# A change to a kernel

A Trainium2 kernel in raw Bass. Each change is traced through the code before it is run; then its result is given, and at the end why.

## The inputs

From the reference program:

~~~python
kernel_name = 'mk_seq_postln_d2_jaxref_r4_8e2c39'
~~~

The reference program's inputs, by name, type and shape:

~~~text
L0_attn_x: float32 [4, 1024, 256]
L0_attn_Wq: float32 [256, 256]
L0_attn_Wk: float32 [256, 256]
L0_attn_Wv: float32 [256, 256]
L0_attn_Wo: float32 [256, 256]
L0_ffn_w_gate: int32 [768, 256]
L0_ffn_w_up: int32 [768, 256]
L0_ffn_w_down: int32 [256, 768]
L1_attn_Wq: float32 [256, 256]
L1_attn_Wk: float32 [256, 256]
L1_attn_Wv: float32 [256, 256]
L1_attn_Wo: float32 [256, 256]
L1_attn_lambda_q1: float32 [16]
L1_attn_lambda_k1: float32 [16]
L1_attn_lambda_q2: float32 [16]
L1_attn_lambda_k2: float32 [16]
L1_attn_ln_w: float32 [32]
L1_attn_ln_b: float32 [32]
L1_ffn_wqkv: float32 [2, 256, 1536]
L1_ffn_q_scale: float32 [2, 64]
L1_ffn_k_scale: float32 [2, 64]
L1_ffn_wo: float32 [2, 512, 256]
L1_ffn_ln_g: float32 [2, 256]
L1_ffn_ln_b: float32 [2, 256]
L1_ffn_w1: float32 [2, 256, 1364]
L1_ffn_b1: float32 [2, 1364]
L1_ffn_w2: float32 [2, 682, 256]
L1_ffn_b2: float32 [2, 256]
~~~

## The kernel

This version passes the check below. Parts that the changes do not touch are left out, as marked.

~~~python
import numpy as np
from collections import Counter
from contextlib import ExitStack
import concourse.bass as bass
from concourse import mybir
F32 = mybir.dt.float32
F32R = mybir.dt.float32r
I32 = mybir.dt.int32
ALU = mybir.AluOpType
ACT = mybir.ActivationFunctionType
AX = mybir.AxisListType
LAMBDA_INIT = 0.8 - 0.6 * float(np.exp(-0.3 * 12))
# ... lines 13 to 19 stand in the diff
             rms=67)
FILL = (5, 16, 19, 29)
class Plan:
    def __init__(self):
        self.steps, self.total, self.value = [], Counter(), {}
        self.slot, self.room = {}, {}
    def add(self, kind, *i, **marks):
        for eng, n in marks.items():
            self.value[eng, kind, i] = (self.total[eng], self.total[eng] + n)
            self.total[eng] += n
        self.steps.append((kind, i))
    def land(self, name, n, kind, *i):
        self.total[name] += 16 * n
        self.value["dma", kind, i] = (name, self.total[name])
    def take(self, ring, kind, *i):
        self.slot[kind, i], self.room[kind, i] = ring.idle.pop(0)
    def use(self, ring, by, kind, *i, **marks):
        self.take(ring, kind, *i)
        self.add(kind, *i, **marks)
        ring.give(self.slot[kind, i], (by, kind, *i))
class Ring:
    def __init__(self, slots, *after):
        self.idle = [(s, after) for s in slots]
    def give(self, slot, *after):
        self.idle.append((slot, after))
    def drop(self, slot):
        return self.idle.pop([s for s, _ in self.idle].index(slot))
# ... lines 47 to 49 left out
    def wait_ge(self, sem, value):
        if value > self.seen.get(sem.name, 0):
            self.e.wait_ge(sem, value)
            self.seen[sem.name] = value
def pipeline(gens, depth, gap=1, side=()):
    waiting, active, n = list(gens), [], 0
    while waiting or active:
        if waiting and len(active) < depth and n >= gap or not active:
            active.append(waiting.pop(0))
            n = 0
        n += 1
        for g in list(active):
            if next(g, "end") == "end":
                active.remove(g)
        for g in side:
            next(g, None)
    for g in side:
        for _ in g:
            pass
def raw32(ap):
    return ap.bitcast(F32)
def products(e, o, parts, first=True):
    n = 0
    for lh, ll, rh, rl in parts:
        for l, r in ((lh, rh), (lh, rl), (ll, rh)):
            n += 1
            ins = e.matmul(o, l, r, start=first and n == 1, stop=n == 3 * len(parts), skip_group_check=True)
    return ins
def build(nc, A, out):
    with ExitStack() as ctx:
        def sem(name):
            return ctx.enter_context(nc.semaphore(name))
        def sbin(c, name, shape, dt=F32):
            return c.enter_context(nc.sbuf_tensor(name, shape, dt))
# ... lines 84 to 94 left out
        shared = sbin(ctx, "shared", [128, 8 * S], F32R)
        tables = sbin(ctx, "tables", [128, 2 * S])
        scl = sbin(ctx, "scl", [128, 2, 2, 64])
# ... lines 98 to 104 stand in the diff
                with ExitStack() as c:
                    a_raw = [sbin(c, f"a_raw{i}", [128, 1024])[:, :] for i in range(2)]
                    a_wkv, a_wq, a_at = [shared[:, a:b].rearrange("p (a b n) -> p a b n", a=2, b=2)
                                         for a, b in ((4 * S, 6 * S), (6 * S, 7 * S), (7 * S, 8 * S))]
                    a_xb = [shared[:, 2 * S * i:2 * S * i + 2 * S].rearrange("p (a b n) -> p a b n", a=2, b=2)
# ... lines 110 to 132 left out
            with ExitStack() as c:
                c_lnw = sbin(c, "c_lnw", [128, 32])
                c_lnb = sbin(c, "c_lnb", [128, 32])
                c_lv = sbin(c, "c_lv", [128, 4, 16])
                c_lt = sbin(c, "c_lt", [128, 2, 16])
# ... lines 138 to 143 stand in the diff
                c_at = [sbin(c, f"c_at{i}", [128, 2, 256], F32R) for i in range(2)]
                c_oo = [sbin(c, f"c_o{i}", [128, 8, 256]) for i in (1, 0)][::-1]
                c_xb = [sbin(c, f"c_xb{i}", [128, 2, 2, 512], F32R) for i in range(2)]
                c_parts = [shared[:, 4 * S * i:4 * S * i + 4 * S].rearrange("p (a b n) -> p a b n", a=2, b=2)
                           for i in range(2)]
                c_qst = [sbin(c, f"c_qst{i}", [128, 2, S], F32R) for i in range(2)]
                c_kst = [sbin(c, f"c_kst{i}", [128, 2, S], F32R) for i in range(2)]
# ... lines 151 to 153 left out
                c_mm = [sbin(c, f"c_mm{i}", [128, 8]) for i in range(2)]
                c_mr = [sbin(c, f"c_mr{i}", [8, 2, 128], F32R) for i in range(3)]
# ... lines 156 to 189 left out
        P = Plan()
        slot, room = P.slot, P.room
# ... lines 192 to 211 left out
        def plan_a():
# ... lines 213 to 266 left out
            for w, n in (("wg", "w_gate"), ("wu", "w_up"), ("wd", "w_down")):
                for k in range(2):
                    ks = slice(k, k + 1) if n != "w_down" else slice(3 * k, 3 * k + 3)
# ... lines 270 to 272 left out
        def plan_b():
            raws = Ring(range(2))
            bank = Ring(range(8))
            def block(bk):
# ... lines 277 to 294 left out
                P.add("b_down", bk, 5, pe=1)
                for k in range(2):
                    P.add("b_add", bk, k, dve=1)
                    bank.give(slot["b_acc", (bk, k)], ("dve", "b_add", bk, k))
                P.add("n_st", "b", bk, dve=8, pool=2)
# ... lines 300 to 318 stand in the diff
                    yield
# ... lines 320 to 350 stand in the diff
                            count[0] += 1
                            while late and late[0][-1] <= count[0]:
                                rows()
# ... lines 354 to 378 stand in the diff
                        post.append(finish_head(n, sh))
                    yield 1
            def finish_head(n, sh):
                yield
                yield
                b, s16 = n // 4, 4 * (n % 4) + sh
# ... lines 385 to 432 left out
            def prepare():
                P.land("tabs", 1, "d_tabs", 0)
                P.add("d_tabs", 0)
                for i in range(6):
                    j, k = (2, 0, 1)[i // 2], i % 2
                    js = slice(512 * j, 512 * j + 512)
# ... lines 439 to 449 left out
                    P.add("w_out", key, pool=2)
                    tmps.give(s, ("pool", "w_out", key))
                    yield
                P.add("d_scl", 0, pool=6)
            normed, done_tiles = set(), set()
# ... lines 455 to 467 stand in the diff
            for _ in range(LEAD):
                next(ahead)
                advance(back)
            after = {s: a for s, a in sbank.idle}
            sbank.idle = [q for q in sbank.idle if q[0] < 2]
            wide.idle = [(k, after[4 + 2 * k] + after[5 + 2 * k]) for k in range(2)]
            for sh in range(4):
                stack(1, sh)
            P.add("c_lam", dve=6, act=1)
            for k, later in enumerate(weigh()):
# ... lines 478 to 493 stand in the diff
                        advance(back)
            P.add("d_begin")
            spare = Ring(range(4, 8), *[(e, "d_begin") for e in ("pe", "act", "dve", "pool")])
            bank.idle = list(spare.idle)
# ... lines 498 to 513 left out
        def plan_d(tail, spare):
# ... lines 515 to 536 left out
            def fetch_qkv(l, j, *after):
                js = slice(512 * j, 512 * j + 512)
# ... lines 539 to 760 left out
        sems = {"pe": sem("tensor_done"), "act": sem("scalar_done"), "dve": sem("vector_done"), "pool": sem("gpsimd_done")}
        for name in sorted({v[0] for (eng, *_), v in P.value.items() if eng == "dma"}):
            sems[name] = sem("landed_" + name)
        PE, SC, VE, GP = sems["pe"], sems["act"], sems["dve"], sems["pool"]
        ends = {}
        count = Counter()
# ... lines 767 to 773 left out
        def of(eng, kind, i, part=None):
            assert kind in kinds or eng == "dma", kind
            if kind in ends:
                return sems[eng], ends[kind][eng]
            if eng == "dma":
                name, v = P.value[eng, kind, i]
                return sems[name], v
            lo, hi = P.value.get((eng, kind, i), (0, 0))
            return sems[eng], hi if part is None else lo + part
        def pe(kind, *i):
            return of("pe", kind, i)
        def act(kind, *i, part=None):
            return of("act", kind, i, part)
        def dve(kind, *i, part=None):
            return of("dve", kind, i, part)
        def pool(kind, *i, part=None):
            return of("pool", kind, i, part)
        def dma(kind, *i):
            return of("dma", kind, i)
        def freed(kind, *i):
            return [of(eng, k, tuple(j)) for eng, k, *j in room[kind, i]]
        def bank_of(kind, *i):
            return banks[slot[kind, i]]
# ... lines 797 to 812 left out
        def turned(e, pairs):
            for o, v in pairs:
                ins = e.transpose(o, v, ident[0:v.shape[0], 0:v.shape[0]])
            return ins
        def tensor(e):
# ... lines 818 to 925 left out
            def b_side(kind, wt, bk, j):
                xb, js = b_xb[bk % 2], slice(128 * j, 128 * j + 128)
# ... lines 928 to 937 left out
            def b_down(bk, j):
# ... lines 939 to 944 left out
                for i in range(4):
                    o = bank_of("b_acc", bk, i // 2)[:, 256 * (i % 2):256 * (i % 2) + 256]
                    for n, (l, r) in enumerate(((0, 0), (0, 1), (1, 0))):
                        ins = e.matmul(o, hp[:, l, 128 * i:128 * i + 128], wd[:, r, j, :],
                                       start=j == 0 and i % 2 == 0 and n == 0, stop=j == 5 and n == 2, skip_group_check=True)
                ins.then_inc(PE, 1)
            def c_x(b, nb, k):
# ... lines 952 to 954 left out
                rows_in("c_x", bank_of("c_x", b, nb, k), range(8 * b + 4 * nb, 8 * b + 4 * nb + 4), k).then_inc(PE, 1)
            def c_val(b, nb, i):
                xb, c0 = c_xb[nb], slice(128 * i, 128 * i + 128)
                w.wait_ge(*pool("w_out", ("v", 1)))
                w.wait_ge(*dve("c_x", b, nb, 1))
                for s in freed("c_val", b, nb, i):
                    w.wait_ge(*s)
# ... lines 962 to 975 stand in the diff
                for s in freed("c_max", n, sh, qt, h):
                    w.wait_ge(*s)
                e.matmul(bank_of("c_max", n, sh, qt, h), c_qst[i][p0:p0 + 48, sh // 2, 128 * qt:128 * qt + 128],
                         c_kst[i][p0:p0 + 48, sh // 2, 512 * h:512 * h + 512],
                         start=True, stop=True, skip_group_check=True).then_inc(PE, 1)
            def c_row(n, sh):
# ... lines 982 to 1000 stand in the diff
                w.wait_ge(*dve("c_val", b, 1, 3))
                w.wait_ge(*act("c_s", n, sh, kt))
                if kt == 0:
                    for s in freed("c_pv", n, sh):
                        w.wait_ge(*s)
                for h in range(2):
                    ins = e.matmul(pv[64 * h:64 * h + 64, :], c_v[b % 2][:, kt, 33 * hd:33 * hd + 64],
                                   p[:, 512 * h:512 * h + 512], start=kt == 0, stop=kt == 7, skip_group_check=True)
                ins.then_inc(PE, 1)
# ... lines 1010 to 1036 left out
            def qkv(l, win, j, p):
                cs, js = slice(128 * (win % 4), 128 * (win % 4) + 128), slice(512 * j, 512 * j + 512)
# ... lines 1039 to 1076 left out
            def d_w(l, win, hq):
# ... lines 1078 to 1084 left out
                for h in range(2):
                    hb = 2 * hq + h
                    for n, vv in enumerate((old, now)):
                        for r, pt in enumerate(both):
                            ins = e.matmul(ob[64 * r:64 * r + 64, 128 * hb:128 * hb + 128],
# ... lines 1090 to 1107 left out
            def f_side(kind, a, l, bk, j):
                m = HT if j < 5 else 112
                js = slice(HT * j, HT * j + m)
# ... lines 1111 to 1119 left out
            def f_a(l, bk, j):
                f_side("f_a", 0, l, bk, j).then_inc(PE, 1)
            def f_down(l, bk, j):
                kk, hp = HT if j < 5 else 113, d_hp[slot["f_hp", (l, bk, j)]]
                w.wait_ge(*pool("w_out", ("w2", l, j, 0)))
# ... lines 1125 to 1129 left out
                for i in range(4):
                    o = bank_of("f_acc", l, bk, i // 2)[:, 256 * (i % 2):256 * (i % 2) + 256]
                    for n, (l_, r) in enumerate(((0, 0), (0, 1), (1, 0))):
                        ins = e.matmul(o, hp[0:kk, l_, 128 * i:128 * i + 128], d_w2[0:kk, r, j, :],
                                       start=j == 0 and i % 2 == 0 and n == 0, stop=j == 5 and n == 2, skip_group_check=True)
# ... lines 1135 to 1141 stand in the diff
            for kind, i in P.steps:
                if kind in parts:
                    parts[kind](*i)
        def scalar(e):
            w = Once(e)
            def b_begin():
                for eng in ("pe", "dve", "pool"):
                    w.wait_ge(*of(eng, "b_begin", ()))
            def c_begin():
                for eng in ("pe", "dve", "pool"):
                    w.wait_ge(*of(eng, "c_begin", ()))
            def d_begin():
                for eng in ("pe", "dve", "pool"):
                    w.wait_ge(*of(eng, "d_begin", ()))
            def w_out(key):
# ... lines 1157 to 1194 left out
            def b_hp_(bk, j):
                n = 6 * bk + j
                w.wait_ge(*pe("b_down", *divmod(n - 3, 6)))
# ... lines 1198 to 1210 stand in the diff
                for kst in c_kst:
                    for p in (32, 96):
                        src = tables[p:p + 32, :].rearrange("p (a n) -> p a n", a=2)
                        e.activation(kst[p:p + 32, :, :], src, ACT.Copy, scale=0.0, bias=1.0).then_inc(SC, 1)
            def c_lam():
# ... lines 1216 to 1227 stand in the diff
                e.activation(c_pv[:, :], bank_of("c_pv", n, sh), ACT.Copy).then_inc(SC, 1)
            def c_ot(b, q):
# ... lines 1230 to 1232 left out
            def d_x(l, bk, k):
                if bk or l:
                    w.wait_ge(*pe("d_qk", *((l, 4 * bk - 1) if bk else (0, NT - 1)), 1))
                if k == 1:
                    w.wait_ge(*dve("d_x", l, bk, 1, part=1))
# ... lines 1238 to 1292 left out
        def vector(e):
# ... lines 1294 to 1404 left out
            def b_u(bk, j):
# ... lines 1406 to 1409 left out
                e.tensor_tensor(b_h[n % 3][:, :], bank_of("b_u", bk, j), b_g[n % 3][:, :], ALU.mult).then_inc(VE, 1)
            def b_add(bk, k):
                xs = x[:, 4 * bk + 2 * k:4 * bk + 2 * k + 2, :]
                w.wait_ge(*pe("b_down", bk, 5))
                e.tensor_tensor(xs, xs, bank_of("b_acc", bk, k).rearrange("p (t d) -> p t d", t=2), ALU.add).then_inc(VE, 1)
            def c_x(b, nb, k):
                w.wait_ge(*act("c_x", b, nb, k))
                e.tensor_tensor(c_xb[nb][:, 1, k, :], bank_of("c_x", b, nb, k), raw32(c_xb[nb][:, 0, k, :]),
                                ALU.subtract).then_inc(VE, 1)
            def c_val(b, nb, i):
                vv = c_v[b % 2][:, 4 * nb + i, 0:264].rearrange("p (h d) -> p h d", h=8)[:, :, 0:32]
                w.wait_ge(*pool("c_tabs"))
                if b >= 2:
# ... lines 1423 to 1454 stand in the diff
                w.wait_ge(*pe("c_row", n, sh))
                e.tensor_copy(row[:, 0, :], p).then_inc(VE, 1)
                w.wait_ge(*dve("c_row", n, sh, part=1))
                e.tensor_tensor(row[:, 1, :], p, raw32(row[:, 0, :]), ALU.subtract).then_inc(VE, 1)
            def c_lam():
                w.wait_ge(*dma("c_lnwb"))
                w.wait_ge(*dma("c_lams"))
                e.tensor_scalar(c_lnw[:, :], c_lnw[:, :], 1.0 - LAMBDA_INIT, None, ALU.mult).then_inc(VE, 1)
                e.tensor_scalar(c_lnb[:, :], c_lnb[:, :], 1.0 - LAMBDA_INIT, None, ALU.mult).then_inc(VE, 1)
                e.tensor_tensor(c_lt[:, 0, :], c_lv[:, 0, :], c_lv[:, 1, :], ALU.mult).then_inc(VE, 1)
                e.tensor_tensor(c_lt[:, 1, :], c_lv[:, 2, :], c_lv[:, 3, :], ALU.mult).then_inc(VE, 1)
                w.wait_ge(*dve("c_lam", part=4))
                e.tensor_reduce(c_ls[:, 0:2], c_lt[:, :, :], AX.X, ALU.add).then_inc(VE, 1)
                w.wait_ge(*act("c_lam"))
# ... lines 1469 to 1475 stand in the diff
                w.wait_ge(*pe("c_ft", n, sh))
                e.reciprocal(rq, pq[:, :, :, 32]).then_inc(VE, 1)
                w.wait_ge(*dve("c_ft", n, sh, part=1))
                if s16 % 2 == 0:
                    dst = c_oo[b % 2][:, :, 32 * hd:32 * hd + 32].rearrange("p (h q) c -> p h q c", h=2)
                    w.wait_ge(*pe("c_ot", b - 2, 7))
                else:
                    for s in freed("c_odd", n, sh):
                        w.wait_ge(*s)
                    e.tensor_scalar(r[:, :], r[:, :], c_ls[:, 5:6], None, ALU.mult).then_inc(VE, 1)
                    w.wait_ge(*dve("c_ft", n, sh, part=2))
                    dst = c_t[slot["c_odd", (n, sh)]][:, 0, 0:256].rearrange("p (h q c) -> p h q c", h=2, q=4)
                e.tensor_tensor(dst[:, 0], pq[:, 0, :, 0:32], rb[:, 0], ALU.mult)
                e.tensor_tensor(dst[:, 1], pq[:, 1, :, 0:32], rb[:, 1], ALU.mult).then_inc(VE, 1)
            def c_n1(b, u):
                o = c_oo[b % 2][:, :, 64 * u:64 * u + 64]
                tmp = c_t[slot["c_n1", (b, u)]]
# ... lines 1493 to 1496 left out
            def c_n2(b, u):
                tmp, rm = c_t[slot["c_n1", (b, u)]], c_rm[u % 2]
# ... lines 1499 to 1628 left out
        def gpsimd(e):
# ... lines 1630 to 1639 left out
            def w_out(key):
# ... lines 1641 to 1670 left out
            def a_sum(ch):
# ... lines 1672 to 1674 left out
                for s in room["a_st", (ch + 1,)]:
                    w.wait_ge(*of(s[0], s[1], tuple(s[2:])))
                e.tensor_tensor(a_st[slot["a_st", (ch + 1,)]][:, :, :, :], a_st[slot["a_st", (ch,)]][:, :, :, :],
                                a_tm[ch % 2][:, :, :, :], ALU.add).then_inc(GP, 1)
            def b_hp_(bk, j):
                n = 6 * bk + j
                w.wait_ge(*act("b_hp", bk, j))
                e.tensor_tensor(b_hp[n % 3][:, 1, :], b_h[n % 3][:, :], raw32(b_hp[n % 3][:, 0, :]), ALU.subtract).then_inc(GP, 1)
            def c_tabs():
# ... lines 1684 to 1705 stand in the diff
            def c_ft(n, sh):
                b, s16 = n // 4, 4 * (n % 4) + sh
                if s16 % 2:
                    hd = s16 // 2
                    dst = c_oo[b % 2][:, :, 32 * hd:32 * hd + 32].rearrange("p (h q) c -> p h q c", h=2)
# ... lines 1711 to 1713 left out
                    e.tensor_tensor(dst[:, 1], dst[:, 1], tq[:, 1], ALU.add).then_inc(GP, 1)
# ... lines 1715 to 1771 left out
        def sync(e):
# ... lines 1773 to 1789 left out
            def w_in(key):
                v, hi, lo, src, scale, by, after = weights[key]
                landed = sems[P.value["dma", "w_in", (key,)][0]]
                for s in freed("w_in", key):
                    w.wait_ge(*s)
                for r, s in src:
                    e.dma_start(v[r] if scale is None else v[r].bitcast(I32), s).then_inc(landed, 16)
            def a_const():
                e.dma_start(a_cm[:, :], A["c_causal"]).then_inc(sems["consts"], 16)
                e.dma_start(a_bm[:, :], A["c_heads"]).then_inc(sems["consts"], 16)
                e.dma_start(a_hm[:, :], A["c_pair"]).then_inc(sems["consts"], 16)
            def c_tabs():
                e.dma_start(cos, A["c_rope_cos"]).then_inc(sems["tabs"], 16)
                e.dma_start(sin, A["c_rope_sin"]).then_inc(sems["tabs"], 16)
                for i, n in enumerate(("q1", "k1", "q2", "k2")):
                    e.dma_start(c_lv[:, i, :], A["L1_attn_lambda_" + n].partition_broadcast(128)).then_inc(sems["lams"], 16)
                e.dma_start(c_lnw[:, :], A["L1_attn_ln_w"].partition_broadcast(128)).then_inc(sems["lnwb"], 16)
# ... lines 1807 to 1825 stand in the diff
                if n >= 2:
                    w.wait_ge(*pe("c_s", n - 2, sh, 7))
# ... lines 1828 to 1839 stand in the diff
                    w.wait_ge(*x_by(0, t))
                e.dma_start(keep[:, 4 * i:4 * i + 4, :], x[:, 4 * i:4 * i + 4, :]).then_inc(sems[f"x{i}"], 16)
            def d_const():
                e.dma_start(d_mask[:, :, :], A["c_masks"]).then_inc(sems["consts"], 16)
                e.dma_start(d_b1[:, :, :], A["L1_ffn_b1"].rearrange("l p n -> p l n")).then_inc(sems["consts"], 16)
                for l in range(2):
                    e.dma_start(d_lg[:, l], A["L1_ffn_ln"][l]).then_inc(sems["consts"], 16)
            def d_hs_(l, win):
                s = slot["d_hs", (l, win)]
                hs, landed = d_hs[s], sems[f"hs{s}"]
# ... lines 1850 to 1883 left out
def constants():
    f4 = np.float32
    p = np.arange(128)
    c = {"c_ident": np.eye(128, dtype=f4), "c_causal": (p[:, None] <= p[None, :]).astype(f4),
# ... lines 1888 to 1897 stand in the diff
    fr = t[:, None] * inv[None, :]
    base = ((hi + f4(0.4 * 64)) / f4(1.4 * 64)).astype(f4)
    sc = np.power(base[None, :], ((t - f4(S // 2)) / f4(64.0))[:, None]).astype(f4)
    two = lambda a: np.concatenate([a, a], axis=-1)
    cos, sin, sc = two(np.cos(fr)), np.concatenate([-np.sin(fr), np.sin(fr)], axis=-1), two(sc)
# ... lines 1903 to 1909 left out
def kernel(**inputs):
# ... lines 1911 to 1913 left out
    I = {k: np.asarray(v) for k, v in inputs.items()}
    rows = lambda w: w.reshape(w.shape[0] // 128, 128, w.shape[1]).transpose(1, 0, 2)
    a = {"L0_attn_x": I["L0_attn_x"]}
    a["L0_attn_Wq"] = rows(I["L0_attn_Wq"].T)
    a["L0_attn_Wkv"] = rows(np.concatenate([I["L0_attn_Wk"].T, I["L0_attn_Wv"].T], axis=1))
# ... lines 1919 to 1929 stand in the diff
        a["L1_ffn_" + n] = np.stack([rows(w) for w in I["L1_ffn_" + n]])
    for n in ("w2", "b2", "q_scale", "k_scale"):
        a["L1_ffn_" + n] = I["L1_ffn_" + n]
    b1 = np.zeros((2, 2, 6 * HT), np.float32)
    b1[:, :, :682] = I["L1_ffn_b1"].reshape(2, 2, 682)
    a["L1_ffn_b1"] = b1.reshape(2, 12, HT).transpose(0, 2, 1)
    a["L1_ffn_ln"] = np.stack([I["L1_ffn_ln_g"].reshape(2, 2, 128), I["L1_ffn_ln_b"].reshape(2, 2, 128)],
                              axis=1).transpose(0, 3, 1, 2)
# ... lines 1938 to 1948 left out
~~~

## The check

Each version is built for the chip and then run in the instruction-level simulator with its race detector on. The run must end, and the outputs must be finite and agree with the reference within bounds. A version can fail by a data race, a semaphore race, a deadlock, NaN or inf, wrong values, a read of memory that it has not written, or a refusal by the build. The simulator fills memory that was never written with NaN and refuses most reads of bytes that still belong to an earlier tile.

## Change 1, to the kernel above

~~~diff
--- before.py
+++ after.py
@@ -13,7 +13,8 @@
 NB, S, D = 4, 1024, 256
 NT = NB * S // 128
 HT = 114
-LEAD = 29
+LEAD = 32
+TURN = (0, 2, 1, 3)
 PERIOD = 32
 STEPS = dict(rows=0, v=6, q=8, k=9, scale=17, turn=20, sim0=25, sim1=29, soft0=29, sim2=29, soft1=32, flip0=36,
              sim3=36, soft2=38, flip1=38, soft3=38, weigh0=43, flip2=43, flip3=44, weigh1=50, out=57, norm=64,
@@ -98,7 +99,12 @@
         wqkv = shared[:, 0:6144].rearrange("p (a b n) -> p a b n", a=2, b=2)
         xpos = tables[:, :].rearrange("p (a b c) -> p a b c", a=4, b=8)
         with ExitStack() as c3:
-            w3 = {n: sbin(c3, "c_" + n, [128, 2, 2, 256], F32R) for n in ("v", "q", "qs", "k", "ks", "o")}
+            w3, c_rt = {}, []
+            for n in ("v", "q", "r0", "k", "r1", "o"):
+                if n in ("r0", "r1"):
+                    c_rt.append(sbin(c3, "c_" + n, [128, 2, 512]))
+                else:
+                    w3[n] = sbin(c3, "c_" + n, [128, 2, 2, 256], F32R)
             with ExitStack() as c2:
                 w2 = {n: sbin(c2, "b_" + n, [128, 2, 6, 256] if n == "wd" else [128, 2, 2, 768], F32R)
                       for n in ("wg", "wu", "wd")}
@@ -138,6 +144,7 @@
                 c_ls = sbin(c, "c_ls", [128, 8])
                 cos, sin = tables[:, 0:S], tables[:, S:2 * S]
                 c_t = [sbin(c, f"c_t{i}", [128, 2, 512]) for i in range(2)]
+                c_pair = [c_rt, c_t]
                 c_pv = sbin(c, "c_pv", [128, 512])
                 c_rr = [sbin(c, f"c_rr{i}", [128, 8]) for i in range(2)]
                 c_rm = [sbin(c, f"c_rm{i}", [128, 3, 16]) for i in range(2)]
@@ -300,19 +307,20 @@
                 yield
                 P.add("n_nm", "b", bk, dve=4)
             pieces = [((n, k), w3[n][:, 0, k:k + 1], w3[n][:, 1, k:k + 1], A["L1_attn_W" + n][:, k:k + 1], None)
-                      for n in ("v", "q", "qs", "k", "ks", "o") for k in range(2)]
+                      for n in ("v", "q", "k", "o") for k in range(2)]
             pipeline([block(i) for i in range(8)], 2, 4,
                      [loader(raws, "raw_b", b_raw, pieces[i::2], ("pool", "pool")) for i in range(2)])
-        maps = [(n, sh) for n in range(16) for sh in range(4)]
+        maps = [(n, sh) for n in range(16) for sh in TURN]
+        nth = {m: k for k, m in enumerate(maps)}
         def parted_by(b, m):
-            return (("pool", "act", "dve") if m == 0 else ("pool", "act", "pool")) if b == 0 else ("pool",) * 3
+            return (("act", "dve") if m == 0 else ("act", "pool")) if b == 0 else ("pool", "pool")
         def plan_c():
             P.land("tabs", 2, "c_tabs")
             P.land("lams", 4, "c_lams")
             P.land("lnwb", 2, "c_lnwb")
             P.add("c_tabs", pool=4)
             bank, sbank, wide = Ring(range(8)), Ring([]), Ring([])
-            tmps, mapped = Ring(range(2)), [0]
+            tmps, pairs = Ring([]), Ring(range(2))
             def values(b, nb):
                 for k in range(2):
                     P.use(bank, "dve", "c_x", b, nb, k, pe=1, act=1, dve=1)
@@ -320,31 +328,30 @@
                 for i in range(4):
                     P.use(bank, "dve", "c_val", b, nb, i, pe=1, dve=1)
                     yield
-            def rotated(b, m):
-                qa, qh, ql = parted_by(b, m)
-                sums = []
-                def parted():
-                    nb, qk = sums.pop(0)
-                    P.add("c_part", b, m, nb, qk, **Counter((qh, ql)))
-                    tmps.give(slot["c_tmp", (b, m, nb, qk)], (ql, "c_part", b, m, nb, qk))
+            def rotated(b):
                 for nb in range(2):
                     for qk in range(2):
-                        P.take(tmps, "c_tmp", b, m, nb, qk)
+                        P.take(pairs, "c_tmp", b, nb, qk)
                         for j in range(2):
-                            P.use(bank, "dve", "c_rot", b, m, nb, qk, j, pe=1, dve=1)
+                            P.use(bank, "dve", "c_rot", b, nb, qk, j, pe=1, dve=2)
                             yield
-                        P.add("c_sum", b, m, nb, qk, **{qa: 1})
-                        sums.append((nb, qk))
-                        if b > 0 or len(sums) == 2 or (nb, qk) == (1, 1):
-                            parted()
-                if sums:
-                    parted()
+                        for m in range(2):
+                            P.add("c_sum", b, nb, qk, m, pool=1)
+                            P.add("c_part", b, nb, qk, m, **Counter(parted_by(b, m)))
+                        pairs.give(slot["c_tmp", (b, nb, qk)],
+                                   *[(parted_by(b, m)[1], "c_part", b, nb, qk, m) for m in range(2)])
+                        if b:
+                            yield
+                            yield
+                turned_by.add(b)
+                while held and b:
+                    stack(*held.pop(0))
             def stack(n, sh):
-                P.land(f"stack{n % 2}{sh}", 6, "c_stack", n, sh)
+                P.land(f"stack{n % 2}{sh}", 12, "c_stack", n, sh)
                 P.add("c_stack", n, sh)
-            late, count = [], [0]
+            late, count, held, turned_by = [], [0], [], set()
             def maxima(n):
-                for sh in range(4):
+                for sh in TURN:
                     for qt in range(8):
                         for h in range(2):
                             P.use(sbank, "dve", "c_max", n, sh, qt, h, pe=1, dve=1)
@@ -354,25 +361,37 @@
                             if (qt, h) != (7, 1):
                                 yield
                     P.add("c_mm", n, sh, dve=1)
-                    late.append((n, sh, count[0] + 2))
+                    late.append((n, sh, count[0] + 6))
                     yield
             def rows():
                 n, sh, _ = late.pop(0)
                 P.land(f"row{n % 2}{sh}", 2, "c_row", n, sh)
                 P.use(sbank, "dve", "c_row", n, sh, pe=1, dve=2)
             def weigh():
-                order = [(n, sh, kt) for n in range(16) for sh in range(4) for kt in range(8)]
-                P.use(wide, "act", "c_s", *order[0], pe=1, act=1)
+                order = [(n, sh, kt) for n, sh in maps for kt in range(8)]
+                def scores(n, sh, kt):
+                    P.take(wide, "c_s", n, sh, kt)
+                    P.add("c_s0", n, sh, kt)
+                    next(ahead, None)
+                    P.add("c_s", n, sh, kt, pe=1, act=1)
+                    wide.give(slot["c_s", (n, sh, kt)], ("act", "c_s", n, sh, kt))
+                    if next(ahead, "end") == "end":
+                        while late:
+                            rows()
+                scores(*order[0])
                 for k, (n, sh, kt) in enumerate(order):
                     if k + 1 < len(order):
-                        P.use(wide, "act", "c_s", *order[k + 1], pe=1, act=1)
+                        scores(*order[k + 1])
                     yield 0
                     if kt == 0:
                         slot["c_pv", (n, sh)], room["c_pv", (n, sh)] = pvb[0]
                     P.add("c_w", n, sh, kt, pe=1)
                     if kt == 7:
                         if n + 2 < 16:
-                            stack(n + 2, sh)
+                            if (n + 2) // 4 in turned_by:
+                                stack(n + 2, sh)
+                            else:
+                                held.append((n + 2, sh))
                         P.add("c_o", n, sh, act=1)
                         pvb[0] = bank.idle.pop(0)
                         bank.give(slot["c_pv", (n, sh)], ("act", "c_o", n, sh))
@@ -455,13 +474,15 @@
             post = []
             pipeline([values(0, 0), values(0, 1)], 2)
             P.add("c_ones", act=4)
-            pipeline([rotated(0, 0)], 1)
+            pipeline([rotated(0)], 1)
+            tmps.idle = [(i, pairs.idle[1][1]) for i in range(2)]
+            pairs.drop(1)
             for sh in range(4):
                 stack(0, sh)
             for k in (0, 1, 4, 5, 6, 7):
                 sbank.idle.append(bank.drop(k))
             pvb = [bank.drop(2)]
-            back = [rotated(0, 1)]
+            back = []
             ahead = (y for n in range(16) for y in maxima(n))
             for _ in range(4):
                 advance(back)
@@ -478,16 +499,13 @@
                 b, u = divmod(k // 64, 4)
                 if k % 256 == 0:
                     if b < 3:
-                        back += [values(b + 1, 0), values(b + 1, 1), rotated(b + 1, 0)]
+                        back += [values(b + 1, 0), values(b + 1, 1)]
                     if b > 0:
                         back += [project(b - 1, q) for q in range(8)]
                 if k == 14 * 64:
                     back.append(prepare())
-                if k % 256 == 128 and b < 3:
-                    back.insert(0, rotated(b + 1, 1))
-                if next(ahead, "end") == "end":
-                    while late:
-                        rows()
+                if k % 256 == 131 and b < 3:
+                    back.insert(0, rotated(b + 1))
                 advance(back if later else post)
                 if k % 256 == 255:
                     while back:
@@ -962,14 +980,14 @@
                 products(e, bank_of("c_val", b, nb, i)[:, 0:256],
                          [(xb[:, 0, k, c0], xb[:, 1, k, c0], w3["v"][:, 0, k, :], w3["v"][:, 1, k, :])
                           for k in range(2)]).then_inc(PE, 1)
-            def c_rot(b, m, nb, qk, j):
-                wt, xb, ms = w3[("q", "qs", "k", "ks")[2 * qk + j]], c_xb[nb], slice(128 * m, 128 * m + 128)
-                w.wait_ge(*pool("w_out", ("ks", 1)))
+            def c_rot(b, nb, qk, j):
+                wt, xb, js = w3["qk"[qk]], c_xb[nb], slice(128 * j, 128 * j + 128)
+                w.wait_ge(*pool("w_out", ("k", 1)))
                 w.wait_ge(*dve("c_x", b, nb, 1))
-                for s in freed("c_rot", b, m, nb, qk, j):
-                    w.wait_ge(*s)
-                products(e, bank_of("c_rot", b, m, nb, qk, j),
-                         [(wt[:, 0, k, ms], wt[:, 1, k, ms], xb[:, 0, k, :], xb[:, 1, k, :]) for k in range(2)]).then_inc(PE, 1)
+                for s in freed("c_rot", b, nb, qk, j):
+                    w.wait_ge(*s)
+                products(e, bank_of("c_rot", b, nb, qk, j),
+                         [(wt[:, 0, k, js], wt[:, 1, k, js], xb[:, 0, k, :], xb[:, 1, k, :]) for k in range(2)]).then_inc(PE, 1)
             def c_max(n, sh, qt, h):
                 i, p0 = n % 2, 64 * (sh % 2)
                 w.wait_ge(*dma("c_stack", n, sh))
@@ -982,19 +1000,21 @@
                 w.wait_ge(*dve("c_mm", n, sh))
                 for s in freed("c_row", n, sh):
                     w.wait_ge(*s)
-                turned(e, [(bank_of("c_row", n, sh)[0:8, 0:128], c_mm[(4 * n + sh) % 2][:, :])]).then_inc(PE, 1)
-            def c_s(n, sh, kt):
+                turned(e, [(bank_of("c_row", n, sh)[0:8, 0:128], c_mm[nth[n, sh] % 2][:, :])]).then_inc(PE, 1)
+            def half_of_s(h, n, sh, kt):
                 i, p0, p = n % 2, 64 * (sh % 2), wides[slot["c_s", (n, sh, kt)]]
+                return e.matmul(p[:, 512 * h:512 * h + 512], c_kst[i][p0:p0 + 50, sh // 2, 128 * kt:128 * kt + 128],
+                                c_qst[i][p0:p0 + 50, sh // 2, 512 * h:512 * h + 512],
+                                start=True, stop=True, skip_group_check=True)
+            def c_s0(n, sh, kt):
                 w.wait_ge(*act("c_ones"))
                 w.wait_ge(*dma("c_stack", n, sh))
                 w.wait_ge(*dma("c_row", n, sh))
                 for s in freed("c_s", n, sh, kt):
                     w.wait_ge(*s)
-                for h in range(2):
-                    ins = e.matmul(p[:, 512 * h:512 * h + 512], c_kst[i][p0:p0 + 50, sh // 2, 128 * kt:128 * kt + 128],
-                                   c_qst[i][p0:p0 + 50, sh // 2, 512 * h:512 * h + 512],
-                                   start=True, stop=True, skip_group_check=True)
-                ins.then_inc(PE, 1)
+                half_of_s(0, n, sh, kt)
+            def c_s(n, sh, kt):
+                half_of_s(1, n, sh, kt).then_inc(PE, 1)
             def c_w(n, sh, kt):
                 b, hd, pv = n // 4, (4 * (n % 4) + sh) // 2, bank_of("c_pv", n, sh)
                 p = c_p[kt % 2]
@@ -1135,7 +1155,7 @@
                 ins.then_inc(PE, 1)
             play(dict(b_begin=b_begin, c_begin=c_begin, d_begin=d_begin, a_x=a_x, a_q=a_q, a_kv=a_kv, a_kt=a_kt_,
                       a_state=a_state, a_am=a_am_, a_out=a_out, a_ot=a_ot, a_at=a_at_, a_wo=a_wo_, b_x=b_x, b_g=b_g_, b_u=b_u,
-                      b_down=b_down, c_x=c_x, c_val=c_val, c_rot=c_rot, c_max=c_max, c_row=c_row, c_s=c_s, c_w=c_w,
+                      b_down=b_down, c_x=c_x, c_val=c_val, c_rot=c_rot, c_max=c_max, c_row=c_row, c_s0=c_s0, c_s=c_s, c_w=c_w,
                       c_ft=c_ft, c_ot=c_ot, c_wo=c_wo, d_x=d_x, d_v=d_v_, d_qk=d_qk, d_turn=d_turn, d_sim=d_sim,
                       d_flip=d_flip, d_w=d_w, d_wo=d_wo_, f_x=f_x, f_g=f_g, f_a=f_a, f_down=f_down))
         def play(parts):
@@ -1198,13 +1218,13 @@
                 w.wait_ge(*dve("b_u", bk, j))
                 e.activation(b_hp[n % 3][:, 0, :], b_h[n % 3][:, :], ACT.Copy).then_inc(SC, 1)
             def c_x(b, nb, k):
-                w.wait_ge(*pe("c_rot", b - 1, 1, 1, 1, 1))
+                w.wait_ge(*pe("c_rot", b - 1, 1, 1, 1))
                 w.wait_ge(*pe("c_x", b, nb, k))
                 e.activation(c_xb[nb][:, 0, k, :], bank_of("c_x", b, nb, k), ACT.Copy).then_inc(SC, 1)
-            def c_part(b, m, nb, qk):
-                if parted_by(b, m)[1] == "act":
-                    tmp, cs = c_t[slot["c_tmp", (b, m, nb, qk)]], slice(512 * nb, 512 * nb + 512)
-                    w.wait_ge(*pool("c_sum", b, m, nb, qk))
+            def c_part(b, nb, qk, m):
+                if parted_by(b, m)[0] == "act":
+                    tmp, cs = c_pair[slot["c_tmp", (b, nb, qk)]][m], slice(512 * nb, 512 * nb + 512)
+                    w.wait_ge(*pool("c_sum", b, nb, qk, m))
                     e.activation(c_parts[m][:, qk, 0, cs], tmp[:, 0, :], ACT.Copy).then_inc(SC, 1)
             def c_ones():
                 w.wait_ge(*dma("c_tabs"))
@@ -1216,12 +1236,12 @@
                 w.wait_ge(*dve("c_lam", part=5))
                 e.activation(c_ls[:, 2:4], c_ls[:, 0:2], ACT.Exp).then_inc(SC, 1)
             def c_s(n, sh, kt):
-                b4 = 8 * (4 * n + sh) + kt
+                b4 = 8 * nth[n, sh] + kt
                 w.wait_ge(*pe("c_w", *maps[(b4 - 2) // 8], (b4 - 2) % 8) if b4 >= 2 else pe("c_s", n, sh, kt))
                 w.wait_ge(*pe("c_s", n, sh, kt))
                 e.activation(c_p[kt % 2][:, :], wides[slot["c_s", (n, sh, kt)]], ACT.Exp, scale=0.5).then_inc(SC, 1)
             def c_o(n, sh):
-                m = 4 * n + sh
+                m = nth[n, sh]
                 if m:
                     w.wait_ge(*pe("c_ft", *maps[m - 1]))
                 w.wait_ge(*pe("c_w", n, sh, 7))
@@ -1423,32 +1443,38 @@
                     w.wait_ge(*pe("c_w", 4 * b - 5, 3, 7))
                 w.wait_ge(*pe("c_val", b, nb, i))
                 e.tensor_copy(vv, bank_of("c_val", b, nb, i)[:, 0:256].rearrange("p (h d) -> p h d", h=8)).then_inc(VE, 1)
-            def c_rot(b, m, nb, qk, j):
+            def c_rot(b, nb, qk, j):
+                even, odd = c_pair[slot["c_tmp", (b, nb, qk)]]
+                cs, p = slice(512 * nb, 512 * nb + 512), bank_of("c_rot", b, nb, qk, j)
                 w.wait_ge(*dma("c_tabs"))
                 if j == 0:
-                    for s in freed("c_tmp", b, m, nb, qk):
+                    for s in freed("c_tmp", b, nb, qk):
                         w.wait_ge(*s)
-                w.wait_ge(*pe("c_rot", b, m, nb, qk, j))
-                e.tensor_tensor(c_t[slot["c_tmp", (b, m, nb, qk)]][:, j, :], bank_of("c_rot", b, m, nb, qk, j),
-                                (cos, sin)[j][:, 512 * nb:512 * nb + 512], ALU.mult).then_inc(VE, 1)
-            def c_part(b, m, nb, qk):
-                if parted_by(b, m)[2] == "dve":
-                    tmp, cs = c_t[slot["c_tmp", (b, m, nb, qk)]], slice(512 * nb, 512 * nb + 512)
-                    w.wait_ge(*act("c_part", b, m, nb, qk))
+                w.wait_ge(*pe("c_rot", b, nb, qk, j))
+                if j == 0:
+                    e.tensor_tensor(even[:, 0, :], p, cos[:, cs], ALU.mult).then_inc(VE, 1)
+                    e.tensor_tensor(odd[:, 1, :], p, sin[:, cs], ALU.mult).then_inc(VE, 1)
+                else:
+                    e.tensor_tensor(even[:, 1, :], p, sin[:, cs], ALU.mult).then_inc(VE, 1)
+                    e.tensor_tensor(odd[:, 0, :], p, cos[:, cs], ALU.mult).then_inc(VE, 1)
+            def c_part(b, nb, qk, m):
+                if parted_by(b, m)[1] == "dve":
+                    tmp, cs = c_pair[slot["c_tmp", (b, nb, qk)]][m], slice(512 * nb, 512 * nb + 512)
+                    w.wait_ge(*act("c_part", b, nb, qk, m))
                     e.tensor_tensor(c_parts[m][:, qk, 1, cs], tmp[:, 0, :], raw32(c_parts[m][:, qk, 0, cs]),
                                     ALU.subtract).then_inc(VE, 1)
             def c_max(n, sh, qt, h):
-                m = 4 * n + sh
+                m = nth[n, sh]
                 w.wait_ge(*pe("c_max", n, sh, qt, h))
                 e.tensor_reduce(c_mx[m % 2][:, qt, h:h + 1], bank_of("c_max", n, sh, qt, h), AX.X, ALU.max).then_inc(VE, 1)
             def c_mm_(n, sh):
-                m = 4 * n + sh
+                m = nth[n, sh]
                 if m >= 2:
                     w.wait_ge(*pe("c_row", *maps[m - 2]))
                 w.wait_ge(*dve("c_max", n, sh, 7, 1))
                 e.tensor_reduce(c_mm[m % 2][:, :], c_mx[m % 2][:, :, :], AX.X, ALU.max, negate=True).then_inc(VE, 1)
             def c_row(n, sh):
-                m = 4 * n + sh
+                m = nth[n, sh]
                 row, p = c_mr[m % 3], bank_of("c_row", n, sh)[0:8, 0:128]
                 if m >= 3:
                     w.wait_ge(*dma("c_row", *maps[m - 3]))
@@ -1469,7 +1495,7 @@
                 e.tensor_scalar(c_ls[:, 5:6], c_ls[:, 3:4], c_ls[:, 2:3], -LAMBDA_INIT, ALU.subtract, ALU.add).then_inc(VE, 1)
             def c_ft(n, sh):
                 b, s16, p = n // 4, 4 * (n % 4) + sh, bank_of("c_ft", n, sh)
-                hd, r = s16 // 2, c_rr[s16 % 2]
+                hd, r = s16 // 2, c_rr[nth[n, sh] % 2]
                 pq = p.rearrange("p (q h c) -> p h q c", q=4, h=2)
                 rq = r[:, :].rearrange("p (h q) -> p h q", h=2)
                 rb = rq.unsqueeze(3).broadcast_to([128, 2, 4, 32])
@@ -1684,22 +1710,22 @@
                 for v in c_v:
                     e.memset(v[:, :, 0:264].rearrange("p t (h c) -> p t h c", h=8)[:, :, :, 32], 1.0).then_inc(GP, 1)
                     e.memset(v[:, :, 264:296], 1.0).then_inc(GP, 1)
-            def c_sum(b, m, nb, qk):
-                tmp = c_t[slot["c_tmp", (b, m, nb, qk)]]
-                w.wait_ge(*dve("c_rot", b, m, nb, qk, 1))
-                e.tensor_tensor(tmp[:, 0, :], tmp[:, 0, :], tmp[:, 1, :], ALU.add).then_inc(GP, 1)
-            def c_part(b, m, nb, qk):
-                qa, qh, ql = parted_by(b, m)
-                tmp, cs = c_t[slot["c_tmp", (b, m, nb, qk)]], slice(512 * nb, 512 * nb + 512)
+            def c_sum(b, nb, qk, m):
+                tmp = c_pair[slot["c_tmp", (b, nb, qk)]][m]
+                w.wait_ge(*dve("c_rot", b, nb, qk, 1))
+                e.tensor_tensor(tmp[:, 0, :], tmp[:, 0, :], tmp[:, 1, :], ALU.add if m else ALU.subtract).then_inc(GP, 1)
+            def c_part(b, nb, qk, m):
+                qh, ql = parted_by(b, m)
+                tmp, cs = c_pair[slot["c_tmp", (b, nb, qk)]][m], slice(512 * nb, 512 * nb + 512)
                 if qh == "pool":
-                    for u in (4 * b - 4 + 2 * m, 4 * b - 3 + 2 * m):
+                    for u in range(4 * b - 4, 4 * b):
                         for sh in range(4):
                             w.wait_ge(*dma("c_stack", u, sh))
-                    w.wait_ge(*pool("c_sum", b, m, nb, qk))
+                    w.wait_ge(*pool("c_sum", b, nb, qk, m))
                     e.tensor_copy(c_parts[m][:, qk, 0, cs], tmp[:, 0, :]).then_inc(GP, 1)
-                    w.wait_ge(*pool("c_part", b, m, nb, qk, part=1))
+                    w.wait_ge(*pool("c_part", b, nb, qk, m, part=1))
                 elif ql == "pool":
-                    w.wait_ge(*act("c_part", b, m, nb, qk))
+                    w.wait_ge(*act("c_part", b, nb, qk, m))
                 if ql == "pool":
                     e.tensor_tensor(c_parts[m][:, qk, 1, cs], tmp[:, 0, :], raw32(c_parts[m][:, qk, 0, cs]),
                                     ALU.subtract).then_inc(GP, 1)
@@ -1807,19 +1833,21 @@
                 e.dma_start(c_lnb[:, :], A["L1_attn_ln_b"].partition_broadcast(128)).then_inc(sems["lnwb"], 16)
             def c_stack(n, sh):
                 b, u = divmod(n, 4)
-                m, i = u // 2, n % 2
-                r0, p0, landed = 16 * (4 * (u % 2) + sh), 64 * (sh % 2), sems[f"stack{i}{sh}"]
+                i, r0, p0 = n % 2, 8 * (4 * u + sh), 64 * (sh % 2)
+                landed = sems[f"stack{i}{sh}"]
                 if n < 2:
                     w.wait_ge(*act("c_ones"))
                 else:
                     w.wait_ge(*pe("c_s", n - 2, sh, 7))
                 for nb in range(2):
                     for qk in range(2):
-                        w.wait_ge(*of(parted_by(b, m)[2], "c_part", (b, m, nb, qk)))
+                        for m in range(2):
+                            w.wait_ge(*of(parted_by(b, m)[1], "c_part", (b, nb, qk, m)))
                 for dst, qk, order in ((c_qst[i], 0, (0, 0, 1)), (c_kst[i], 1, (0, 1, 0))):
                     for r, part in enumerate(order):
-                        e.dma_start(raw32(dst[p0 + 16 * r:p0 + 16 * r + 16, sh // 2, :]),
-                                    raw32(c_parts[m][r0:r0 + 16, qk, part, :])).then_inc(landed, 16)
+                        for m in range(2):
+                            p = p0 + 16 * r + 8 * m
+                            e.dma_start(raw32(dst[p:p + 8, sh // 2, :]), raw32(c_parts[m][r0:r0 + 8, qk, part, :])).then_inc(landed, 16)
             def c_row(n, sh):
                 i, r, landed = n % 2, 64 * (sh % 2) + 48, sems[f"row{n % 2}{sh}"]
                 w.wait_ge(*act("c_ones"))
@@ -1828,12 +1856,12 @@
                 w.wait_ge(*dve("c_row", n, sh))
                 for k in range(2):
                     e.dma_start(raw32(c_qst[i][r + k:r + k + 1, sh // 2, :]).rearrange("o (q n) -> o q n", q=8),
-                                raw32(c_mr[(4 * n + sh) % 3][:, k, :])).then_inc(landed, 16)
+                                raw32(c_mr[nth[n, sh] % 3][:, k, :])).then_inc(landed, 16)
             def d_tabs(l):
                 if l:
                     w.wait_ge(*dve("d_qk", 0, NT - 1, 1))
                 else:
-                    w.wait_ge(*dve("c_rot", 3, 1, 1, 1, 1))
+                    w.wait_ge(*dve("c_rot", 3, 1, 1, 1))
                 e.dma_start(xpos, A["c_xpos"]).then_inc(sems["tabs"], 16)
             def keep_(i):
                 for t in range(4 * i, 4 * i + 4):
@@ -1888,10 +1916,9 @@
          "c_heads": (p[:, None] // 16 == np.arange(8)[None, :]).astype(f4),
          "c_pair": (p[:, None] // 16 % 2 == np.arange(2)[None, :]).astype(f4)}
     inv = (f4(1.0) / np.power(f4(10000.0), np.arange(0, 16, 2, dtype=f4) / f4(16))).astype(f4)
-    fr = np.repeat(np.arange(S, dtype=f4)[:, None] * inv[None, :], 2, axis=-1)
-    sign = np.where(np.arange(16) % 2 == 0, -1.0, 1.0).astype(f4)
-    c["c_rope_cos"] = np.tile(np.cos(fr).T, (8, 1))
-    c["c_rope_sin"] = np.tile((np.sin(fr) * sign).T, (8, 1))
+    fr = np.arange(S, dtype=f4)[:, None] * inv[None, :]
+    c["c_rope_cos"] = np.tile(np.cos(fr).T, (16, 1))
+    c["c_rope_sin"] = np.tile(np.sin(fr).T, (16, 1))
     hi = np.arange(0, 64, 2, dtype=f4)
     inv = (f4(1.0) / np.power(f4(10000.0), hi / f4(64))).astype(f4)
     t = np.arange(S, dtype=f4)
@@ -1919,11 +1946,10 @@
     a["L0_attn_Wo"] = rows(I["L0_attn_Wo"].T)
     for n in ("w_gate", "w_up", "w_down"):
         a["L0_ffn_" + n] = rows(I["L0_ffn_" + n].T)
-    swap = np.arange(256) ^ 1
+    parity = np.concatenate([np.arange(0, 256, 2), np.arange(1, 256, 2)])
     for n in "qkvo":
-        a["L1_attn_W" + n] = rows(I["L1_attn_W" + n].T)
-    for n in "qk":
-        a["L1_attn_W" + n + "s"] = rows(I["L1_attn_W" + n].T[:, swap])
+        wt = I["L1_attn_W" + n].T
+        a["L1_attn_W" + n] = rows(wt[:, parity] if n in "qk" else wt)
     for n in ("lambda_q1", "lambda_k1", "lambda_q2", "lambda_k2", "ln_w", "ln_b"):
         a["L1_attn_" + n] = I["L1_attn_" + n]
     for n in ("wqkv", "wo", "w1"):
~~~

### Trace

1. The diff, in order.
- `LEAD` 32; `TURN = (0, 2, 1, 3)`.
- `w3` loses `qs` and `ks`; `c_rt` takes two [128, 2, 512] buffers in their places; `c_pair = [c_rt, c_t]`.
- Plan: `pieces` drop to v, q, k, o. `maps` follow `TURN`, with `nth` as the inverse. `rotated(b)` uses ring `pairs`. Stacks are 12 DMAs and may be `held`. Rows are due after 6 counts, not 2. `scores` splits `c_s` around one `next(ahead)`. `tmps` is filled after `rotated(0)`.
- PE: `c_rot` over feature halves, `c_s0`/`c_s`. Act, DVE and Pool: indices by `nth`, `c_rot` with two products, `c_sum` as add or subtract, `c_part` per parity.
- Sync: `c_stack`, `c_row`, `d_tabs`. Host: tables for 8 frequencies, `parity` column order.

2. Space. `[128, 2, 2, 256]` F32R is 4096 bytes per partition, and `[128, 2, 512]` F32 is also 4096. The new names stand in the old positions, so the total does not grow.

3. Arithmetic. `parity` puts feature 16h+2i at even column 8h+i, with its odd partner at the same index of the second half. Table row p holds frequency p%8, from `np.tile(..., (16, 1))` over 8 rows, 128 rows in all. `even` receives e·cos in half 0 and o·sin in half 1, and `c_sum` subtracts for m=0. `odd` receives o·cos and e·sin, and m=1 adds. The old signed table gave the same two formulas. `r0 = 8*(4u+sh)` selects the subhead; for u=3, sh=3 that is rows 120 to 127. Q and K both use 8 even rows then 8 odd rows, so the dot product is unchanged. Closed.

4. Weights. Who writes `w3["k"]` before `c_rot`? The wait is `pool("w_out", ("k", 1))`. The loaders take `pieces[i::2]`: loader 0 has every k=0 piece, loader 1 every k=1 piece, both with `("pool", "pool")`. They advance alternately, loader 0 first, so ("q",·) and ("k",0) precede ("k",1) in Pool's counts. `c_val` still waits for ("v",1).

5. Pair buffers for b=0. The ring starts [0,1]; the four takes are 0, 1, 0, 1, and the ring ends [0,1]. `pairs.idle[1]` is therefore slot 1, `c_t`, with the marks dve `c_part(0,1,1,0)` and pool `c_part(0,1,1,1)`. Do these cover the Activation readers? DVE's part waits for `act("c_part", ...)` at m=0, and Pool's waits for it in the `elif` branch at m=1. Both `c_t` buffers enter `tmps` with both marks, and `pairs.drop(1)` removes the alias. For b≥1 only `c_rt` circulates; from the second take of b=1 on, DVE waits at j=0 for both Pool parts, counting both Pool increments. `c_sum` waits for the second `c_rot`, whose total of 2 increments per call covers all four products.

6. Overwriting `c_parts`. Every unit of a batch now reads both parity buffers. Pool waits for stacks 4b-4 to 4b-1, all sh. For b=1, `stack(3,3)` is planned after the resume from k=126, and `rotated(1)` enters at k=131, so Pool's wait follows its producers in the plan. The 12 DMAs agree with `P.land(..., 12)`: 2 destinations, 3 parts, 2 parities. Reuse of one stack semaphore by n and n+2 is separated by `pe("c_s", n - 2, sh, 7)`, after PE has waited for the full earlier count.

7. Could `c_max(4,0)` precede the rotation it needs on PE and deadlock? Maxima of n=4 start at next number 257. After 32 lead steps that is number 225 inside `scores`, hence call 113, around k=222. `rotated(1)` has 16 yields and advances on odd k from 131, so it ends near k=163. Held stacks (4,0) and (4,2) are flushed there, and later ones go out directly. The middle batches shift by 256. `values(b+1)` stands ahead of the projects and has finished by then. No cycle.

8. Rows and the moved `ahead`. Old trips gave 16 calls per map; now 8 `scores` with two calls each give 16. Row j is due at count 16(j+1)+6. Before `c_s0(j,0)` the count is 32+16j, against 22+16j needed, leaving 10. At the end, 1024 yields are used after call 496; call 497 flushes map 63, and that map's first score is call 505. Closed, first trip to last.

9. The split score. `c_s0` waits for the stack, the row and the wide slot; half 1 carries the increment. Activation waits for that count. The Trainium skill (TensorE) states that MATMULs complete in program order, so half 0 has landed too. The `c_max` between them uses banks 0 and 1, apart from the wides on 4 to 7. `c_s0(k+1)` needs Activation's score k-1, which needs `c_w` k-3, planned before.

10. Order 0, 2, 1, 3. Even subheads write `c_oo` before their odd partners add. `c_mx`, `c_mm`, `c_mr` and `c_rr` rotate by `nth`; the reuse waits of `c_mm` and `c_mr` use `maps[m-...]`. The last map of each unit is still sh=3, so `pe("c_w", 4*b-5, 3, 7)` still means the last one.

11. Other reuse. `c_x` waits for `pe("c_rot", b-1, 1, 1, 1)`, the last reader of both `c_xb`. `d_tabs` waits for the last DVE `c_rot` total, after the second table multiply. `prepare` writes `wqkv` over `shared[0:6144]`, which both parity buffers now occupy until stack 15; its guard stands in lines 439 to 449, left out. The PE `c_ft` body and the middle of `finish_head` are left out as well. No printed line shows a fault there.

12. Weighing. The riskiest new access is Pool's rewrite of both `c_parts` while stacks still read them; the loop `for u in range(4 * b - 4, 4 * b)` closes it. The plan-order deadlock is excluded with about 60 trips to spare. What remains is the unseen guard of `prepare` and any unseen index still using `4*n+sh`. The forecast is a pass.

Verdict before the run: it passes the check (chance of passing: 82 in 100).

### Result

The version passed the check. It also gave the right result on a Trainium2 chip.

## Why change 1 passed

A near version deadlocked:

~~~text
DeadlockException: Deadlock detected!
simulate(): machine quiescent with 36 timeline(s) still parked — deadlock:
  core 0 I-19472: parked on SemWait { wait: SyncWait { sync_type: semaphore, id: 100, ant_name: Some("tensor_done"), wait_mode: sem_ge_imm, wait_value: Some(747), wait_reg: None }, receive_overhead_ns: 8 }
  core 0 I-25429: parked on SemWait { wait: SyncWait { sync_type: semaphore, id: 103, ant_name: Some("gpsimd_done"), wait_mode: sem_ge_imm, wait_value: Some(236), wait_reg: None }, receive_overhead_ns: 11 }
[cut]
~~~

From that version to this one:

~~~diff
--- before.py
+++ after.py
@@ -344,8 +344,11 @@
                             yield
                             yield
+                turned_by.add(b)
+                while held and b:
+                    stack(*held.pop(0))
             def stack(n, sh):
                 P.land(f"stack{n % 2}{sh}", 12, "c_stack", n, sh)
                 P.add("c_stack", n, sh)
-            late, count = [], [0]
+            late, count, held, turned_by = [], [0], [], set()
             def maxima(n):
                 for sh in TURN:
@@ -386,5 +389,8 @@
                     if kt == 7:
                         if n + 2 < 16:
-                            stack(n + 2, sh)
+                            if (n + 2) // 4 in turned_by:
+                                stack(n + 2, sh)
+                            else:
+                                held.append((n + 2, sh))
                         P.add("c_o", n, sh, act=1)
                         pvb[0] = bank.idle.pop(0)
@@ -499,5 +505,5 @@
                 if k == 14 * 64:
                     back.append(prepare())
-                if k % 256 == 97 and b < 3:
+                if k % 256 == 131 and b < 3:
                     back.insert(0, rotated(b + 1))
                 advance(back if later else post)
~~~

It could most easily have broken where batch b+1's rotation enters the engine queues. For every unit of the old batch, Pool's `c_part` waits on `dma("c_stack", u, sh)`. The stacks of unit 3 are planned in the resumes from k = 78, 94, 110 and 126. `if k % 256 == 131` puts `rotated(1)` after all four.

The near version entered at 97, with `stack(3, 1)` and `stack(3, 3)` still to come. Pool's first part then waits for both, and sync's `c_stack` waits for `pe("c_s", n - 2, sh, 7)`, here (1, 1) and then (1, 3). After batch 0 one pair slot circulates, so DVE's next `c_rot` waits for Pool's part. DVE then frees no banks, and PE stops before the second of these scores at the latest. The parked waits on `tensor_done` 747 and `gpsimd_done` 236 are likely sync's and DVE's sides of this cycle; the message does not name the pair.

The later entry opens a second gap. `stack(4, 0)` and `stack(4, 2)` fall at 142 and 158, before the rotation ends near 163. They would wait on sync for parts not yet planned. `turned_by` and `held` defer them until it ends, well before the first maximum of unit 4 near k = 222. Removing `held` alone: not run. The rule comes from the code: each engine plays `P.steps` in order.

The trace in hindsight. The forecast was right. Step 6 decided it: `stack(3,3)` is planned "after the resume from k=126", and the rotation enters at 131. Step 7 supplied the other side, with the held stacks flushed near 163 and the first need at about 222. Step 12 ranked the rewrite of `c_parts` as the riskiest access; the wait it cites is also one edge of the near version's cycle. Step 4's loader order, step 7's pace of `advance`, and step 11's guard of `prepare`, PE `c_ft` and `finish_head` rested on left-out lines. The simulator pass settles these for the checked run, and the chip run gave the right result.

To carry over. When a planned block of work moves to buffers shared by a whole batch, compare its entry point with the plan position of every transfer its engines wait for, and hold back transfers that need its results until its last step is planned.
